# Differential attention layer with a group-routed mixture-of-experts feed-forward block

A Trainium2 kernel in raw Bass, and a series of changes to it. Each change is traced through the code, then its result is given.

The kernel runs in phases: `project` forms queries, keys and values, `attend` runs the differential attention, and `experts` runs the feed-forward part. In `experts` each of four batches passes through NX blocks, four shared and NE routed: TensorE's `up` fills `ps_h`, ACT's `relu` evacuates it, the vector engine or GpSimd forms `M.act`, `high` and `low` split it into two parts, and `down` accumulates into `ps_o`. The two-slot buffers `M.relu`, `M.act`, `M.act_h` and `M.act_l` are reused every second block. Between blocks the engines prepare the next batch: `square`, `mean_square`, the head and row normalisations, and the routing. Every engine has its own instruction stream, and only semaphore counts order them; several of these semaphores start at 2 so that the first two blocks find their slots free.

## The inputs

The reference program's inputs, by name, type and shape:

~~~text
L0_attn_x: float32 [4, 512, 256]
L0_attn_Wq: float32 [256, 256]
L0_attn_Wk: float32 [256, 256]
L0_attn_Wv: float32 [256, 256]
L0_attn_Wo: float32 [256, 256]
L0_attn_lq1: float32 [8]
L0_attn_lk1: float32 [8]
L0_attn_lq2: float32 [8]
L0_attn_lk2: float32 [8]
L0_ffn_router_weight: float32 [16, 256]
L0_ffn_e_bias: float32 [16]
L0_ffn_w_up: float32 [16, 256, 128]
L0_ffn_w_down: float32 [16, 128, 256]
L0_ffn_shared_up: float32 [256, 512]
L0_ffn_shared_down: float32 [512, 256]
~~~

## The kernel

This version passes the check below. Parts that the changes do not touch are left out, as marked.

~~~python
import math
from contextlib import ExitStack
from collections import namedtuple
import concourse.bass as bass
from concourse import mybir
F32 = mybir.dt.float32
F32R = mybir.dt.float32r
BF16 = mybir.dt.bfloat16
ALU = mybir.AluOpType
ACT = mybir.ActivationFunctionType
AX = mybir.AxisListType
P = 128
LAMBDA_INIT = 0.8 - 0.6 * math.exp(-0.3 * 12)
EPS = 1e-5
GROUPS = 4
MASKED = -2.0e38
FAR = -1.0e30
class Shapes:
    pass
class Tensors:
    pass
def named(found):
    return namedtuple("Named", sorted(found))(**found)
def allocator(nc, stack, where, block=""):
    def tensor(name, shape, dt=F32):
        where[name] = stack.enter_context(nc.sbuf_tensor(block + name, list(shape), dt))
    def banks(name, n):
        where[name] = [stack.enter_context(nc.psum_tensor(f"{block}{name}{i}", [P, 512], F32))
                                for i in range(n)]
    def sems(names):
        for name in names.split():
            where[name] = stack.enter_context(nc.semaphore(block + name))
    return tensor, banks, sems
def chained(eng, semaphore, base=0):
    count = [0]
    def link(ins):
        count[0] += 1
        ins.then_inc(semaphore, 1)
        eng.wait_ge(semaphore, base + count[0])
    link.count = count
    return link
def stand(eng, passed):
    eng.sem_inc(passed, 1)
def matmul3(pe, o, w, m, start=True, stop=True):
    pe.matmul(o, w[0], m[1], start=start, stop=False)
    pe.matmul(o, w[1], m[0], start=False, stop=False)
    return pe.matmul(o, w[0], m[0], start=False, stop=stop)
def entries(buf, first, n):
    return buf[:, bass.ds(first, n), :]
def entry(buf, at):
    return entries(buf, at, 1).rearrange("p a s -> p (a s)")
# ... lines 52 to 64 left out
PARTS_STORED = (4 * 2 + 1) * 16
STORED_EARLY = 2
# ... lines 67 to 75 left out
def load_v(sp, K, S, i, j):
    sp.dma_start(K.v_ring[:, j].rearrange("p t h w -> p (t h w)"),
                 S.v[bass.ds(i, 1)].rearrange("g p w -> (g p) w")).then_inc(K.v_loaded[j], 16)
STEP_LOADS = 1 + 4
def project(nc, D, K, S):
    B, T, E, TB, KC, G, HD, VD, VW = D.B, D.T, D.E, D.TB, D.KC, D.G, D.HD, D.VD, D.VW
    made = {}
    with ExitStack() as st:
# ... lines 84 to 102 left out
        w_loaded = [st.enter_context(nc.semaphore(f"w_loaded{n}")) for n in range(4)]
        x_loaded = [st.enter_context(nc.semaphore(f"x_loaded{n}")) for n in range(TB + B - 1)]
# ... lines 105 to 107 left out
        M = named(made)
        LN_STEPS = 2 * TB
        block = st.enter_context(nc.Block())
        @block.sync
        def _(sp):
            for b in range(B):
                for t in range(TB) if b == 0 else (None,):
                    tiles = slice(t, t + 1) if b == 0 else slice(b * TB, (b + 1) * TB)
                    sp.dma_start(M.x[:, tiles], S.x.rearrange("b (t p) e -> p (b t) e", p=P)[:, tiles]
                                 ).then_inc(x_loaded[t if b == 0 else TB - 1 + b], 16)
            def store(b):
                sp.wait_ge(M.ph_ready, 4 * b + 4)
                sp.wait_ge(M.pl_ready, 4 * b + 4 + 4)
                sp.wait_ge(M.v_copied, TB * b + TB + 4)
                store_parts(sp, D, K, S, b)
# ... lines 123 to 132 left out
        def _(act):
# ... lines 134 to 137 left out
            def high(n):
                act.wait_ge(w_loaded[n], 16)
                act.copy(M.w_h[:, n] if n < 3 else K.wo_h[:, :, :], M.w_raw[:, n]).then_inc(M.w_high, 1)
            def spread(b):
                act.wait_ge(M.var_ready, b + 1)
                act.activation(M.std[:, :], M.mv[:, :, 1], ACT.Sqrt, bias=K.eps_col[:, 0:1]
                               ).then_inc(M.std_ready, 1)
            def turned_high(b):
                act.wait_ge(M.xT_turned, b + 2)
                act.wait_ge(M.v_done, b + 1)
                for c in range(KC):
                    act.copy(entry(M.xT_h, KC * (b % 2) + c), M.ps_t[c][:, :]).then_inc(M.xTh_ready, 1)
            def parts_high(b):
                for c in range(4):
                    act.wait_ge(M.qk_done, 4 * b + c + 1)
                    act.activation(entry(K.part_h, 4 * b + c), M.ps_qk[c][:, :], ACT.Copy,
                                   scale=D.SCALE if c < KC else 1.0).then_inc(M.ph_ready, 1)
            def values(b):
                act.wait_ge(M.v_done, b + 3)
                for t in range(TB):
                    act.copy(K.v_stage[:, bass.ds(b, 1), :, t, :, 0:VD].rearrange("p o g h d -> p (o g) h d"),
                             M.ps_v[t // 2][:, (t % 2) * E:(t % 2 + 1) * E].rearrange(
                                 "p (g h d) -> p g h d", g=G, d=VD)).then_inc(M.v_copied, 1)
            act.activation(M.table[:, :], K.eps_col[:, :], ACT.Sqrt).then_inc(M.table_in, 1)
            for n in range(3):
# ... lines 163 to 180 left out
        def _(pool):
# ... lines 182 to 192 left out
            def low(n):
                high_half = M.w_h[:, n] if n < 3 else K.wo_h[:, :, :]
                low_half = M.w_l[:, n] if n < 3 else K.wo_l[:, :, :]
                pool.wait_ge(M.w_high, n + 1)
                pool.tensor_tensor(low_half, M.w_raw[:, n], high_half.bitcast(F32),
                                   ALU.subtract).then_inc(M.w_low, 1)
# ... lines 199 to 215 left out
        def _(dve):
            def x_tile(b, t):
                return entry(M.x, b * TB + t)
            def norm(b):
                for t in range(TB):
                    if isinstance(b, int) and b == 0:
                        dve.wait_ge(x_loaded[t], 16)
                    dve.bn_stats(M.stats[:, t, :], x_tile(b, t)).then_inc(M.dve_step, 1)
                dve.wait_ge(M.dve_step, LN_STEPS * b + TB)
                stand(dve, M.passed)
                for t in range(TB):
                    dve.bn_aggr(M.mv[:, t, :], M.stats[:, t, :]).then_inc(
                        M.var_ready if t == TB - 1 else M.dve_step, 1)
                dve.wait_ge(M.std_ready, b + 1)
                dve.reciprocal(M.rstd[:, :], M.std[:, :]).then_inc(M.dve_step, 1)
                dve.wait_ge(M.dve_step, LN_STEPS * b + 2 * TB)
                dve.wait_ge(M.xT_turned, b + 1)
                for t in range(TB):
                    dve.tensor_scalar(M.xn[:, t, :], x_tile(b, t), M.mv[:, t, 0:1],
                                      M.rstd[:, t:t + 1], ALU.subtract, ALU.mult).then_inc(M.xn_ready, 1)
            def turned_low(b):
                for c in range(KC):
                    dve.wait_ge(M.xTh_ready, KC * b + c + 1)
                    at = KC * (b % 2) + c
                    dve.tensor_tensor(entry(M.xT_l, at), M.ps_t[c][:, :], entry(M.xT_h, at).bitcast(F32),
                                      ALU.subtract).then_inc(M.xTl_ready, 1)
            def parts_low(b):
                for c in range(4):
                    dve.wait_ge(M.ph_ready, 4 * b + c + 1)
                    dve.scalar_tensor_tensor(entry(K.part_l, 4 * b + c), M.ps_qk[c][:, :],
                                             D.SCALE if c < KC else 1.0,
                                             entry(K.part_h, 4 * b + c).bitcast(F32), ALU.mult,
                                             ALU.subtract).then_inc(M.pl_ready, 1)
            norm(0)
# ... lines 250 to 259 left out
            pairs = M.lam_in[:, :, :].rearrange("p (a two) d -> p a two d", two=2)
            link(dve.tensor_tensor(M.lam_pr[:, :, :], pairs[:, :, 0, :], pairs[:, :, 1, :], ALU.mult))
            dve.tensor_reduce(M.lam_sum[:, :], M.lam_pr[:, :, :], AX.X, ALU.add).then_inc(M.lam_dot, 1)
            dve.wait_ge(M.lam_exped, 1)
# ... lines 264 to 266 left out
        def _(pe):
            pe.wait_ge(M.ident_set, 2)
            def turn(b):
                pe.wait_ge(M.xTl_ready, KC * b + KC)
                for t in range(TB):
                    pe.wait_ge(M.xn_ready, TB * b + t + 1)
                    for c in range(KC):
                        ins = pe.transpose(M.ps_t[c][:, t * P:(t + 1) * P],
                                           M.xn[:, t, c * P:(c + 1) * P], K.ident[:, :])
                ins.then_inc(M.xT_turned, 1)
# ... lines 277 to 291 left out
                pe.wait_ge(M.v_copied, 4 * b + 4)
                for t in range(TB):
                    for c in range(KC):
                        ins = matmul3(pe, M.ps_v[t // 2][:, (t % 2) * E:(t % 2 + 1) * E],
                                      [x[:, KC * j + c, t * P:(t + 1) * P] for x in (M.xT_h, M.xT_l)],
                                      [w[:, 2, c, :] for w in (M.w_h, M.w_l)],
                                      start=c == 0, stop=c == KC - 1)
                ins.then_inc(M.v_done, 1)
            def pair(b, last=False):
                for j in range(2):
                    queries_keys(b + j, j)
                    if not (last and j == 1):
                        turn(b + j + 1)
                    values(b + j, j)
            turn(0)
            with pe.Fori(0, B // 2 - 1) as r:
                pair(2 * r)
            pair(B - 2, last=True)
def mix_tensors(D, tensor):
    H = D.G * 2 * D.TB
    tensor("square", [P, H, D.VD])
    tensor("mean_sq", [P, H])
    tensor("head_std", [P, H])
    tensor("head_rstd", [P, H])
    tensor("normed", [P, D.TB, D.E])
    tensor("stats", [P, D.TB, 6])
    tensor("mv", [P, D.TB, 2])
    tensor("std", [P, D.TB])
    tensor("rstd", [P, D.TB])
def heads_T(K, low, c):
    return K.q_ring[:, 0, 2 * low + c, :]
def rows_T(K, b, low, c):
    return K.q_ring[:, bass.ds(1 + b % 2, 1), 2 * low + c, :].rearrange("p o t -> p (o t)")
def square(pool, D, K, M, b):
    heads = entries(K.attn, b * D.G, D.G).rearrange("p g (x d) -> p (g x) d", d=D.VD)
    pool.tensor_tensor(M.square[:, :, :], heads, heads, ALU.mult).then_inc(K.squared, 1)
def head_spread(act, D, K, M, b):
    act.wait_ge(K.mean_ready, b + 1)
    act.activation(M.head_std[:, :], M.mean_sq[:, :], ACT.Sqrt, bias=K.eps_col[:, 0:1],
                   scale=1.0 / D.VD).then_inc(K.head_std_ready, 1)
def heads_high(act, D, K, M, b):
    act.wait_ge(K.heads_turned, b + 1)
    for c in range(D.KC):
        act.copy(heads_T(K, 0, c), M.ps_t[c][:, :]).then_inc(K.aTh_ready, 1)
def spread(act, D, K, M, b):
    act.wait_ge(K.var_ready, b + 1)
    act.activation(M.std[:, :], M.mv[:, :, 1], ACT.Sqrt, bias=K.eps_col[:, 0:1]
                   ).then_inc(K.std_ready, 1)
def rows_high(act, D, K, M, b):
    act.wait_ge(K.rows_turned, b + 2)
    for c in range(D.KC):
        act.copy(rows_T(K, b, 0, c), M.ps_t[c][:, :]).then_inc(K.xTh_ready, 1)
def mean_square(dve, D, K, M, b):
    dve.wait_ge(K.squared, b + 1)
    dve.tensor_reduce(M.mean_sq[:, :], M.square[:, :, :], AX.X, ALU.add).then_inc(K.mean_ready, 1)
def head_scale(dve, D, K, M, b):
    link = chained(dve, K.dve_step, D.MIX_STEPS * b)
    dve.wait_ge(K.head_std_ready, b + 1)
    link(dve.reciprocal(M.head_rstd[:, :], M.head_std[:, :]))
    link(dve.tensor_scalar(M.head_rstd[:, :], M.head_rstd[:, :], 1.0 - LAMBDA_INIT, None, ALU.mult))
def norm_heads(dve, D, K, M, b):
    dve.wait_ge(K.rows_turned, b + 1)
    heads = entries(K.attn, b * D.G, D.G).rearrange("p g (t h d) -> p g t h d", t=D.TB, d=D.VD)
    scale = M.head_rstd[:, :].rearrange("p (g t h) -> p g t h", t=D.TB, h=2)
    for t in range(D.TB):
        dve.tensor_tensor(M.normed[:, t, :].rearrange("p (g h d) -> p g h d", g=D.G, d=D.VD),
                          heads[:, :, t], scale[:, :, t].unsqueeze(3).to_broadcast([P, D.G, 2, D.VD]),
                          ALU.mult).then_inc(K.heads_normed, 1)
def heads_low(dve, D, K, M, b):
    for c in range(D.KC):
        dve.wait_ge(K.aTh_ready, D.KC * b + c + 1)
        dve.tensor_tensor(heads_T(K, 1, c), M.ps_t[c][:, :], heads_T(K, 0, c).bitcast(F32),
                          ALU.subtract).then_inc(K.aTl_ready, 1)
def add_rows(dve, D, K, M, b):
    dve.wait_ge(K.x_loaded, 16 * b + 16)
    dve.wait_ge(K.projected, b + 1)
    for pair in range(2):
        rows = entries(K.x_sb, b * D.TB + 2 * pair, 2).rearrange("p t e -> p (t e)")
        dve.tensor_tensor(rows, rows, M.ps_x[pair][:, :], ALU.add).then_inc(K.dve_step, 1)
def row_stats(dve, D, K, M, b):
    base = D.MIX_STEPS * b + 2
    dve.wait_ge(K.dve_step, base + 2)
    stand(dve, M.passed)
    for t in range(D.TB):
        dve.bn_stats(M.stats[:, t, :], entry(K.x_sb, b * D.TB + t)).then_inc(K.dve_step, 1)
    dve.wait_ge(K.dve_step, base + 2 + D.TB)
    stand(dve, M.passed)
    for t in range(D.TB):
        dve.bn_aggr(M.mv[:, t, :], M.stats[:, t, :]).then_inc(
            K.var_ready if t == D.TB - 1 else K.dve_step, 1)
def norm_rows(dve, D, K, M, b):
    dve.wait_ge(K.std_ready, b + 1)
    dve.reciprocal(M.rstd[:, :], M.std[:, :]).then_inc(K.dve_step, 1)
    dve.wait_ge(K.dve_step, D.MIX_STEPS * b + 4 + 2 * D.TB)
    dve.wait_ge(K.heads_turned, b + 1)
    for t in range(D.TB):
        dve.tensor_scalar(M.normed[:, t, :], entry(K.x_sb, b * D.TB + t), M.mv[:, t, 0:1],
                          M.rstd[:, t:t + 1], ALU.subtract, ALU.mult).then_inc(K.rows_normed, 1)
def rows_low(dve, D, K, M, b):
    for c in range(D.KC):
        dve.wait_ge(K.xTh_ready, D.KC * b + c + 1)
        dve.tensor_tensor(rows_T(K, b, 1, c), M.ps_t[c][:, :], rows_T(K, b, 0, c).bitcast(F32),
                          ALU.subtract).then_inc(K.xTl_ready, 1)
def turn_heads(pe, D, K, M, b):
    pe.wait_ge(K.heads_normed, D.TB * b + D.TB)
    pe.wait_ge(K.y_ready, 2 * b + 2)
    turn(pe, D, K, M, K.heads_turned)
def turn_rows(pe, D, K, M, b):
    pe.wait_ge(K.rows_normed, D.TB * b + D.TB)
    turn(pe, D, K, M, K.rows_turned)
def turn(pe, D, K, M, semaphore):
    for c in range(D.KC):
        for t in range(D.TB):
            ins = pe.transpose(M.ps_t[c][:, t * P:(t + 1) * P],
                               M.normed[:, t, c * P:(c + 1) * P], K.ident[:, :])
    ins.then_inc(semaphore, 1)
# ... lines 408 to 417 left out
def attend(nc, D, K, S):
    T, TB, VD, VW, SH, ROWS, HD, STEPS = D.T, D.TB, D.VD, D.VW, D.SH, D.ROWS, D.HD, D.STEPS
    RING, E, KC, NS, NX = D.RING, D.E, D.KC, D.NS, D.NX
    ROUNDS = STEPS // RING
    made = {}
    with ExitStack() as st:
# ... lines 424 to 429 left out
        tensor("recip", [P, 2, TB, 2, 2])
        tensor("first", [P, TB, 2, VD])
        tensor("second", [P, TB, 2, VD])
        tensor("neg_max", [P, TB, SH])
        tensor("neg_max2", [P, TB, 2, SH], F32R)
        made["ps_s"] = st.enter_context(nc.psum_tensor("ps_s", [P, 2, 2, 512], F32))
# ... lines 436 to 440 left out
        weights_loaded = [st.enter_context(nc.semaphore(f"weights_loaded{j}")) for j in range(2)]
        m_loaded = [st.enter_context(nc.semaphore(f"m_loaded{j}")) for j in range(RING)]
        sems("passed pv_zeroed s_filled exp_done max_filled max_read max_step max_halves m_turned "
             "m_copied weights_high weights_low cut_done pv_stage pv_copied out_turned acc_stored recip_step recip_ready parts_ready mixed")
        M = named(made)
        def chunk(u):
            if u < 2:
                return [(n, 2 * u + n, 0, 0) for n in range(2)]
            if u < 4:
                return [(n, 2 * (u - 2) + n, kb, col) for n in range(2) for kb, col in ((1, 0), (3, 384))]
            return [(s // 2, s, 2, 256 * (s % 2)) for s in range(SH)]
        CHUNKS = 5
        WEIGHT_ROUNDS = NX // RING
        FILLS = [(3, [s]) for s in range(SH)] + [(2, [s]) for s in range(SH)] + [(1, [0, 1]), (1, [2, 3])] \
            + [(0, list(range(SH)))]
        NF = len(FILLS)
        block = st.enter_context(nc.Block())
        @block.sync
        def _(sp):
            def load_weights(n, j):
                sp.wait_ge(M.weights_low, n + 1)
                up, down = M.weights[:, j % 2, 0:E], M.weights[:, j % 2, E:2 * E]
                if isinstance(n, int):
                    sources = S.shared_up[:, n * P:(n + 1) * P], S.shared_down[n * P:(n + 1) * P, :]
                else:
                    e = bass.ds(n - NS, 1)
                    sources = (S.w_up[e].rearrange("o a i -> (o a) i"), S.w_down[e].rearrange("o i e -> (o i) e"))
                sp.dma_start(up.rearrange("p (c i) -> p c i", c=KC), sources[0].rearrange("(c p) i -> p c i", p=P)
                             ).then_inc(weights_loaded[j % 2], 16)
                sp.dma_start(down, sources[1]).then_inc(weights_loaded[j % 2], 16)
            def load_max(i, j):
                sp.wait_ge(M.m_copied, i + 1)
                for s in range(SH):
                    sp.dma_start(K.q_ring[3 * ROWS:3 * ROWS + 2, j, s, :].bitcast(F32),
                                 M.m_rows[s::SH, j % 2, :].bitcast(F32)).then_inc(m_loaded[j], 16)
# ... lines 476 to 507 left out
        def _(pool):
# ... lines 509 to 512 left out
            def split_low(n, j):
                at = entry(K.ffn_h, n), entry(K.ffn_l, n)
                pool.wait_ge(M.weights_high, n + 1)
                pool.tensor_tensor(at[1], M.weights[:, j % 2, :], at[0].bitcast(F32), ALU.subtract
                                   ).then_inc(M.weights_low, 1)
            def cut(view):
                pool.affine_select(out=view, in_=view, pattern=[[0, SH], [1, P]], compare_op=ALU.is_ge,
                                   fill=0.0, base=0, channel_multiplier=-1).then_inc(M.cut_done, 1)
            def mix(i, j):
# ... lines 522 to 524 left out
                for n, o in enumerate((M.first, M.second)):
                    pool.tensor_tensor(o[:, :, :, :], pv[:, :, :, n, 0:VD],
                                       M.recip[:, j % 2, :, :, n].unsqueeze(3).to_broadcast([P, TB, 2, VD]),
                                       ALU.mult).then_inc(M.parts_ready, 1)
                pool.wait_ge(M.parts_ready, 2 * i + 2)
                pool.tensor_tensor(entry(K.attn, i), M.first[:, :, :, :].rearrange("p t h d -> p (t h d)"),
# ... lines 531 to 568 left out
            def exp(i, u, parity):
                act.wait_ge(M.s_filled, CHUNKS * i + u + 1)
                act.wait_ge(M.pv_stage, 3 * i + u // 2 + 1)
                act.activation(M.probs[:, u], M.ps_s[:, parity], ACT.Exp).then_inc(M.exp_done, 1)
            def copy_max(i, j):
                act.wait_ge(M.m_turned, i + 1)
                act.copy(M.m_rows[:, j % 2, :], M.ps_turn[0][0:2 * SH, :]).then_inc(M.m_copied, 1)
            def copy_pv(i):
                act.wait_ge(M.pv_stage, 3 * i + 3 + 3)
                act.wait_ge(M.out_turned, i + 1)
                act.copy(M.pv_copy[:, :], M.ps_pv[0][:, :]).then_inc(M.pv_copied, 1)
            def split_high(n, j):
                turn = n // 2 if isinstance(n, int) else r_turns[0] * (RING // 2) + j // 2
                act.wait_ge(weights_loaded[j % 2], 32 * (turn + 1))
                act.copy(entry(K.ffn_h, n), M.weights[:, j % 2, :]).then_inc(M.weights_high, 1)
# ... lines 584 to 616 left out
        def _(dve):
# ... lines 618 to 620 left out
            def reduce(i, j, f, first=False):
# ... lines 622 to 625 left out
                dve.tensor_reduce(M.neg_max[:, tile, heads[0]:heads[-1] + 1],
                                  M.ps_m[(NF * j + f) % 2][:, 0:len(heads) * (tile + 1) * P]
                                  .rearrange("p (s k) -> p s k", s=len(heads)),
                                  AX.X, ALU.max, negate=True).then_inc(M.max_read, 1)
            def halves(i, first=False):
                dve.wait_ge(M.max_read, NF * i + NF + 2)
                if not first:
# ... lines 633 to 638 left out
            def store(i, j):
# ... lines 640 to 650 left out
                odd = r.rearrange("p t h two -> p (t h) two")[:, :, 1]
                dve.tensor_scalar(odd, odd, K.neg_lam[:, 0:1], None, ALU.mult).then_inc(M.recip_ready, 1)
            def step(i, j, first=False, last=False):
                ahead = not (last and j >= RING - 2)
# ... lines 655 to 686 left out
        def _(pe):
# ... lines 688 to 713 left out
            def turn_max(i):
                pe.wait_ge(M.max_halves, i + 1)
                for t in range(TB):
                    ins = pe.transpose(M.ps_turn[0][0:2 * SH, t * P:(t + 1) * P],
                                       M.neg_max2[:, t].bitcast(F32).rearrange("p h s -> p (h s)"),
                                       K.ident[:, :])
                ins.then_inc(M.m_turned, 1)
# ... lines 721 to 735 left out
            def turn_out(i):
                pe.wait_ge(M.pv_copied, i + 2)
                for t in range(TB):
                    ins = pe.transpose(M.ps_turn[0][:, t * P:(t + 1) * P],
                                       M.pv_copy[:, t * P:(t + 1) * P], K.ident[:, :])
                ins.then_inc(M.out_turned, 1)
            def step(i, j, first=False, last=False):
# ... lines 743 to 745 left out
                def more(*fills):
                    if ahead:
                        for f in fills:
                            maxima(i + 2, (j + 2) % RING, f)
# ... lines 750 to 780 left out
                more(9, 10)
                if last and j == 2:
                    project_heads(pe, D, K, M, 0)
            for i in range(2):
# ... lines 785 to 802 left out
def experts(nc, D, K, S):
    B, T, E, TB, KC, G, VD, NE, NX, NS = D.B, D.T, D.E, D.TB, D.KC, D.G, D.VD, D.NE, D.NX, D.NS
    GS = NE // GROUPS
    made = {}
    with ExitStack() as st:
# ... lines 808 to 834 left out
        weight_loaded = [st.enter_context(nc.semaphore(f"weight_loaded{j}")) for j in range(4)]
        sems("passed order_set rw_turned rw_high rw_low rw_zeroed "
             "logits_done logits_copied logits_turned scored comb_ready comb_turned comb_stored "
             "up_done relu_done weighted act_done high_done low_done down_done out_copied out_turned y_stored")
        M = named(made)
        def later(what, b, n, last):
            if n < NX:
                what(b, n)
            elif not last:
                what(b + 1, n - NX)
        def activate(eng, b, n):
            k = NX * b + n
            if n < NS:
                eng.wait_ge(M.relu_done, k + 1 + 2)
                eng.wait_ge(M.low_done, k + 1)
                left = M.relu[:, n % 2, :]
            else:
                eng.wait_ge(M.weighted, NE * b + n - NS + 1 + 4)
                left = M.act[:, n % 2, :]
            eng.tensor_tensor(M.act[:, n % 2, :], left, M.relu[:, n % 2, :], ALU.mult
                              ).then_inc(M.act_done, 1)
        def low(eng, b, n):
            k = NX * b + n
            eng.wait_ge(M.high_done, k + 1 + 2)
            eng.wait_ge(M.down_done, k + 1)
            eng.tensor_tensor(M.act_l[:, n % 2, :], M.act[:, n % 2, :], M.act_h[:, n % 2, :].bitcast(F32),
                              ALU.subtract).then_inc(M.low_done, 1)
        block = st.enter_context(nc.Block())
        @block.sync
        def _(sp):
            def store_comb(b):
                sp.wait_ge(K.comb_copied, b + 2)
                sp.dma_start(S.comb[:, bass.ds(b * T, T)], M.combT[:, :]).then_inc(M.comb_stored, 16)
                sp.wait_ge(M.comb_stored, 16 * b + 32)
                stand(sp, M.passed)
            def load_weight(b, e):
                sp.wait_ge(M.weighted, NE * b + e + 1)
                sp.dma_start(M.weight[:, e % 4, :],
                             S.comb[e:e + 1, bass.ds(b * T, T)].rearrange("o t -> (o t)").partition_broadcast(P)
                             ).then_inc(weight_loaded[e % 4], 16)
            def store_out(b, pair):
                sp.wait_ge(K.y_ready, 2 * b + pair + 1 + 4)
                sp.dma_start(S.out.rearrange("b (t p) e -> p (b t) e", p=P)[:, bass.ds(b * TB + 2 * pair, 2), :],
                             M.y[:, pair]).then_inc(M.y_stored, 16)
            store_comb(0)
            def batch(b, first=False, last=False):
                for e in range(NE):
                    load_weight(b, e)
                    if e == 4 and not first:
                        store_out(b - 1, 0)
                        store_out(b - 1, 1)
                if not last:
                    store_comb(b + 1)
            batch(0, first=True)
            with sp.Fori(1, B - 1) as b:
                batch(b)
            batch(B - 1, last=True)
            store_out(B - 1, 0)
            store_out(B - 1, 1)
            sp.wait_ge(M.y_stored, 16 * 2 * B + 16)
        @block.gpsimd
        def _(pool):
            pool.sem_inc(M.weighted, 4)
            pool.sem_inc(M.y_stored, 16)
            pool.sem_inc(M.comb_turned, 1)
            pool.sem_inc(M.comb_stored, 16)
            pool.sem_inc(M.relu_done, 2)
            pool.sem_inc(M.out_copied, KC)
            def weigh(b, n):
                e = n - NS
                k = NX * b + n
                pool.wait_ge(M.relu_done, k + 1 + 2)
                pool.wait_ge(weight_loaded[e % 4], 16 * ((NE // 4) * b + e // 4 + 1))
                pool.wait_ge(M.low_done, k + 1)
                pool.tensor_tensor(M.act[:, n % 2, :], M.relu[:, n % 2, :], M.weight[:, e % 4, :],
                                   ALU.mult).then_inc(M.weighted, 1)
            pool.memset(M.rw_h[:, :, :].bitcast(F32), 0.0).then_inc(M.rw_zeroed, 1)
            pool.memset(M.rw_l[:, :, :].bitcast(F32), 0.0).then_inc(M.rw_zeroed, 1)
            for e in range(NE):
                pool.memset(M.order[:, e:e + 1], float(NE - e)).then_inc(M.order_set, 1)
            def next_square(b):
                pool.wait_ge(K.mean_ready, b + 1)
                square(pool, D, K, M, b + 1)
            def shared(b):
                activate(pool, b, 0)
                for n in range(NS):
                    if n + 1 < NS:
                        activate(pool, b, n + 1)
                    low(pool, b, n)
                    if n == 1:
                        next_square(b)
            def batch(b, first=False, last=False):
                if first:
                    shared(b)
                elif not last:
                    next_square(b)
                for n in range(NS, NX):
                    weigh(b, n)
            batch(0, first=True)
            with pool.Fori(1, B - 1) as b:
                batch(b)
            batch(B - 1, last=True)
        @block.scalar
        def _(act):
            act.sem_inc(M.low_done, 2)
            act.sem_inc(M.down_done, 2)
            act.sem_inc(M.act_done, 2)
            act.sem_inc(M.out_turned, 2)
            def copy_logits(b):
                act.wait_ge(M.logits_done, b + 1)
                act.copy(M.logitsT[:, :], M.ps_x[0][0:NE, :]).then_inc(M.logits_copied, 1)
            def score(b):
                act.wait_ge(M.logits_turned, b + 1)
                act.activation(M.score[:, :, :].rearrange("p t e -> p (t e)"),
                               M.ps_x[1][:, 0:TB * NE], ACT.Sigmoid).then_inc(M.scored, 1)
            def copy_comb(b):
                act.wait_ge(M.comb_turned, b + 2)
                act.wait_ge(M.comb_stored, 16 * b + 16)
                act.copy(M.combT[:, :], M.ps_x[0][0:NE, :]).then_inc(K.comb_copied, 1)
            def relu(b, n):
                k = NX * b + n
                act.wait_ge(M.up_done, k + 1)
                act.wait_ge(M.act_done, k + 1)
                act.activation(M.relu[:, n % 2, :], M.ps_h[n % 2][:, :], ACT.Relu).then_inc(M.relu_done, 1)
            def high(b, n):
                k = NX * b + n
                act.wait_ge(M.act_done, k + 1 + 2)
                act.wait_ge(M.down_done, k + 1)
                act.copy(M.act_h[:, n % 2, :], M.act[:, n % 2, :]).then_inc(M.high_done, 1)
            def copy_out(b):
                act.wait_ge(M.down_done, NX * b + NX + 2)
                act.wait_ge(M.out_turned, 2 * b + 2)
                for c in range(KC):
                    act.copy(M.outT[:, c, :], M.ps_o[c][:, :]).then_inc(M.out_copied, 1)
# ... lines 969 to 977 left out
            def batch(b, first=False, last=False):
                for n in range(NX):
                    later(relu, b, n + 2, last)
                    later(high, b, n + 1, last)
                    if first and n == 2:
                        copy_comb(0)
                        head_spread(act, D, K, M, 1)
                    if not last:
                        if n == 1 and not first:
                            head_spread(act, D, K, M, b + 1)
                        if n == 4:
                            heads_high(act, D, K, M, b + 1)
                        if n == 8:
                            spread(act, D, K, M, b + 1)
                        if n == 10:
                            rows_high(act, D, K, M, b + 1)
                        if n == 11:
                            copy_logits(b + 1)
                        if n == 12:
                            score(b + 1)
                        if n == 19:
                            copy_comb(b + 1)
                copy_out(b)
# ... lines 1001 to 1005 left out
        def _(dve):
            STEPS = D.MIX_STEPS
            def over(x, n):
                return x[:, :].unsqueeze(2).to_broadcast([P, TB, n])
            def top(link, vals, n, hot):
                key = M.top_key[:, :, 0:n]
                link(dve.tensor_reduce(M.top_val[:, :], vals, AX.X, ALU.max))
                link(dve.tensor_tensor(key, vals, over(M.top_val, n), ALU.is_equal))
                link(dve.tensor_tensor(key, key, M.order[:, 0:n].unsqueeze(1).to_broadcast([P, TB, n]), ALU.mult))
                link(dve.tensor_reduce(M.top_val[:, :], key, AX.X, ALU.max))
                link(dve.tensor_tensor(hot, key, over(M.top_val, n), ALU.is_equal))
            def top_one(link, vals, n, hot):
                top(link, vals, n, hot)
                link(dve.scalar_tensor_tensor(vals, hot, FAR, vals, ALU.mult, ALU.add))
            def top_other(link, vals, n, hot, both):
                top(link, vals, n, hot)
                link(dve.tensor_tensor(both, both, hot, ALU.add))
            def route(b, part):
# ... lines 1024 to 1027 left out
                if part == 0:
# ... lines 1029 to 1037 left out
                    link(dve.tensor_copy(M.group_mask[:, :, :], M.group_score[:, :, :]))
                elif part == 1:
                    top_one(link, M.group_mask[:, :, :], GROUPS, groups[0])
                elif part == 2:
                    top_other(link, M.group_mask[:, :, :], GROUPS, groups[1], groups[0])
                    link(dve.tensor_tensor(
                        M.biased[:, :, :].rearrange("p t (g k) -> p t g k", g=GROUPS),
                        M.biased[:, :, :].rearrange("p t (g k) -> p t g k", g=GROUPS),
                        groups[0].unsqueeze(3).to_broadcast([P, TB, GROUPS, GS]), ALU.mult))
                elif part == 3:
                    top_one(link, M.biased[:, :, :], NE, chosen)
                elif part == 4:
                    top_other(link, M.biased[:, :, :], NE, other, chosen)
                else:
                    link(dve.tensor_tensor(chosen, chosen, M.score[:, :, :], ALU.mult))
                    link(dve.tensor_reduce(M.top_val[:, :], chosen, AX.X, ALU.add))
                    link(dve.tensor_scalar(M.top_val[:, :], M.top_val[:, :], 1e-20, None, ALU.add))
                    link(dve.reciprocal(M.top_val[:, :], M.top_val[:, :]))
                    dve.wait_ge(M.comb_turned, b + 1)
                    dve.tensor_tensor(M.comb[:, :, :], chosen, over(M.top_val, NE), ALU.mult
                                      ).then_inc(M.comb_ready, 1)
            def add_out(b, pair):
                dve.wait_ge(M.out_turned, 2 * b + pair + 1 + 2)
                dve.wait_ge(M.y_stored, 32 * b + 16)
                rows = entries(K.x_sb, b * TB + 2 * pair, 2)
                dve.tensor_tensor(M.y[:, pair].rearrange("p t e -> p (t e)"),
                                  rows.rearrange("p t e -> p (t e)"), M.ps_t[pair][:, :], ALU.add
                                  ).then_inc(K.y_ready, 1)
            dve.sem_inc(M.high_done, 2)
            dve.wait_ge(M.rw_high, 1)
            dve.tensor_tensor(M.rw_l[:, :, 0:NE], M.ps_x[0][:, 0:KC * NE].rearrange("p (c e) -> p c e", c=KC),
                              M.rw_h[:, :, 0:NE].bitcast(F32), ALU.subtract).then_inc(M.rw_low, 1)
            dve.wait_ge(M.order_set, NE)
            dve.wait_ge(K.router_loaded, 32)
            for part in range(6):
                route(0, part)
            def batch(b, first=False, last=False):
                for n in range(NX):
                    if not (first and n + 1 < NS):
                        later(lambda b, n: low(dve, b, n), b, n + 1, last)
                    if not (first and n + 2 < NS):
                        later(lambda b, n: activate(dve, b, n), b, n + 2, last)
                    if n in (1, 2) and not first:
                        add_out(b - 1, n - 1)
                    if not last:
                        if n == 0:
                            mean_square(dve, D, K, M, b + 1)
                        if n == 2:
                            head_scale(dve, D, K, M, b + 1)
                        if n == 3:
                            norm_heads(dve, D, K, M, b + 1)
                        if n == 4:
                            heads_low(dve, D, K, M, b + 1)
                        if n == 6:
                            add_rows(dve, D, K, M, b + 1)
                        if n == 7:
                            row_stats(dve, D, K, M, b + 1)
                        if n == 9:
                            norm_rows(dve, D, K, M, b + 1)
                        if n == 10:
                            rows_low(dve, D, K, M, b + 1)
                        if 13 <= n < 19:
                            route(b + 1, n - 13)
            batch(0, first=True)
            with dve.Fori(1, B - 1) as b:
                batch(b)
            batch(B - 1, last=True)
            add_out(B - 1, 0)
            add_out(B - 1, 1)
        @block.tensor
        def _(pe):
            def logits(b):
                pe.wait_ge(K.xTl_ready, KC * b + KC)
                pe.wait_ge(K.var_ready, b + 1)
                for c in range(KC):
# ... lines 1113 to 1116 left out
            def turn_logits(b):
                pe.wait_ge(M.logits_copied, b + 1)
                stand(pe, M.passed)
                for t in range(TB):
                    ins = pe.transpose(M.ps_x[1][:, t * NE:(t + 1) * NE],
                                       M.logitsT[:, t * P:(t + 1) * P], K.ident[0:NE, 0:NE])
                ins.then_inc(M.logits_turned, 1)
            def turn_comb(b):
                pe.wait_ge(M.comb_ready, b + 1)
                for t in range(TB):
                    ins = pe.transpose(M.ps_x[0][0:NE, t * P:(t + 1) * P], M.comb[:, t, :], K.ident[:, :])
                ins.then_inc(M.comb_turned, 1)
            def up(b, n):
                pe.wait_ge(M.relu_done, NX * b + n + 1)
                for c in range(KC):
                    ins = matmul3(pe, M.ps_h[n % 2][:, :], [w[:, n, c * P:(c + 1) * P] for w in (K.ffn_h, K.ffn_l)],
                                  [rows_T(K, b, low, c) for low in range(2)],
                                  start=c == 0, stop=c == KC - 1)
                ins.then_inc(M.up_done, 1)
            def down(b, n):
                if n == 0:
                    pe.wait_ge(M.out_copied, KC * b + KC)
                pe.wait_ge(M.low_done, NX * b + n + 1 + 2)
                for c in range(KC):
                    ins = matmul3(pe, M.ps_o[c][:, :],
                                  [w[:, n, E + c * P:E + (c + 1) * P] for w in (K.ffn_h, K.ffn_l)],
                                  [a[:, n % 2, :] for a in (M.act_h, M.act_l)],
                                  start=n == 0, stop=n == NX - 1)
                ins.then_inc(M.down_done, 1)
            def turn_out(b, pair):
# ... lines 1147 to 1163 left out
            def batch(b, first=False, last=False):
                for n in range(NX):
                    later(up, b, n + 2, last)
                    if not first and n < 2:
                        turn_out(b - 1, n)
                    if first and n == 3:
                        turn_comb(0)
                    if not last:
                        if n == 4:
                            turn_heads(pe, D, K, M, b + 1)
                        if n == 6:
                            project_heads(pe, D, K, M, b + 1)
                        if n == 10:
                            turn_rows(pe, D, K, M, b + 1)
                        if n == 11:
                            logits(b + 1)
                        if n == 12:
                            turn_logits(b + 1)
                        if n == 19:
                            turn_comb(b + 1)
                    down(b, n)
# ... lines 1185 to 1190 left out
def layer_kernel(nc, x, wq, wk, wv, wo, lq1, lk1, lq2, lk2, router_w, e_bias, w_up, w_down,
                 shared_up, shared_down, out):
    D, S = Shapes(), Tensors()
    kept = {}
    D.B, D.T, D.E = x.shape
    D.HD = lq1.shape[0]
    D.VD = 2 * D.HD
    D.VW = D.VD + 1
    D.KC = D.E // P
    D.TB = D.T // P
# ... lines 1201 to 1203 left out
    D.STEPS = D.B * D.G
    D.NE = router_w.shape[0]
    D.NS = shared_up.shape[1] // P
    D.NX = D.NS + D.NE
    D.SCALE = D.HD ** -0.5
    assert D.KC == 2 and D.TB == 4 and D.ROWS == 32 and w_up.shape[2] == P and D.STEPS % 4 == 0 and D.NS == 4 and D.B == 4
    S.x, S.wq, S.wk, S.wv, S.wo, S.lq1, S.lk1, S.lq2, S.lk2 = x, wq, wk, wv, wo, lq1, lk1, lq2, lk2
    S.router_w, S.e_bias, S.w_up, S.w_down = router_w, e_bias, w_up, w_down
# ... lines 1212 to 1214 left out
    S.q = nc.dram_tensor("q_halves", [D.STEPS, D.SH, D.HD, 3, D.T], F32R, kind="Internal").ap()
    S.k = nc.dram_tensor("k_halves", [D.STEPS, D.SH, D.HD, 3, D.T], F32R, kind="Internal").ap()
    S.v = nc.dram_tensor("values", [D.STEPS, P, D.TB * 2 * D.VW], F32, kind="Internal").ap()
    S.comb = nc.dram_tensor("comb_rows", [D.NE, D.B * D.T], F32, kind="Internal").ap()
    with ExitStack() as ctx:
# ... lines 1220 to 1228 left out
        with ExitStack() as attention:
# ... lines 1230 to 1240 left out
            for name in ("x_loaded squared mean_ready head_std_ready dve_step heads_normed heads_turned "
                         "aTh_ready aTl_ready projected var_ready std_ready rows_normed rows_turned "
                         "xTh_ready xTl_ready y_ready comb_copied router_loaded").split():
                kept[name] = attention.enter_context(nc.semaphore("mix_" + name))
            tensor("rw_raw", [D.NE, D.E])
            tensor("bias", [P, D.NE])
            kept["parts_stored"] = attention.enter_context(nc.semaphore("parts_stored"))
            for name in ("kq_loaded", "v_loaded"):
                kept[name] = [attention.enter_context(nc.semaphore(f"{name}{j}")) for j in range(D.RING)]
            K = named(kept)
# ... lines 1251 to 1253 left out
_INS = ['L0_attn_x', 'L0_attn_Wq', 'L0_attn_Wk', 'L0_attn_Wv', 'L0_attn_Wo', 'L0_attn_lq1', 'L0_attn_lk1',
        'L0_attn_lq2', 'L0_attn_lk2', 'L0_ffn_router_weight', 'L0_ffn_e_bias', 'L0_ffn_w_up',
        'L0_ffn_w_down', 'L0_ffn_shared_up', 'L0_ffn_shared_down']
def kernel(**inputs):
# ... lines 1258 to 1263 left out
    for name in _INS:
        a = _np.ascontiguousarray(inputs[name])
        arrays[f"in_{name}_dram"] = a
        args.append(nc.dram_tensor(f"in_{name}_dram", a.shape, _mybir.dt.from_np(a.dtype), kind="ExternalInput").ap())
    shape = inputs['L0_attn_x'].shape
    out = nc.dram_tensor("out_0_dram", shape, _mybir.dt.float32, kind="ExternalOutput").ap()
# ... lines 1270 to 1273 left out
~~~

## The check

Each version is built for the chip and then run in the instruction-level simulator with its race detector on. The run must end, and the outputs must be finite and agree with the reference within bounds. A version can fail by a data race (a PSUM bank conflict among them), a semaphore race, a deadlock, NaN or inf, wrong values, a read of memory that it has not written, or a refusal by the build. The simulator fills memory that was never written with NaN and refuses most reads of bytes that still belong to an earlier tile.

## Change 1, to the kernel above

~~~diff
--- before.py
+++ after.py
@@ -1075,8 +1075,8 @@
                 for n in range(NX):
                     if not (first and n + 1 < NS):
                         later(lambda b, n: low(dve, b, n), b, n + 1, last)
-                    if not (first and n + 2 < NS):
-                        later(lambda b, n: activate(dve, b, n), b, n + 2, last)
+                    if NS <= n + 2 < NX:
+                        activate(dve, b, n + 2)
                     if n in (1, 2) and not first:
                         add_out(b - 1, n - 1)
                     if not last:
~~~

The vector engine's loop in `experts` now calls `activate` only for blocks `NS` to `NX - 1` of its own batch, and no longer for a batch's first `NS` blocks. Two things are to be checked: whether every block of every batch still has one engine that issues its `activate`, and whether `act_done` still reaches each count that `relu` and `high` wait for.

In batch 0 GpSimd's `shared(b)` issues `activate` for blocks 0 to 3, and the vector engine's new `if NS <= n + 2 < NX:` covers blocks 4 to NX - 1. In later batches GpSimd runs only `next_square` and `weigh`, because `shared(b)` stands under `if first:`. The removed `later` call carried `n + 2` past NX into `b + 1` and served blocks 2 and 3 at n 0 and 1. Blocks 0 to 3 of batches 1 to 3 now have no engine that issues their `activate`.

`act_done` starts at 2 and batch 0 adds NX, so it rests at NX + 2. At n = NX - 1 ACT runs `relu` for block 1 of batch 1, which needs NX + 2 and passes. Then `high` for block 0 of batch 1 needs `k + 1 + 2`, which is NX + 3. The next increment in any queue is the vector engine's `activate` for block 4 of batch 1, behind its `low` for block 0. That `low` needs `high_done` at NX + 3; it holds NX + 2, and the next to raise it is the parked `high`. ACT and the vector engine wait on each other for good.

Verdict: it deadlocks.

Result: the version deadlocked.

~~~text
DeadlockException: Deadlock detected!
simulate(): machine quiescent with 13 timeline(s) still parked — deadlock:
  Core 0: ACT waits for DVE, DVE waits for ACT.
  The program has branches, so an instruction said to be still to come may never run.
  Core 0: ACT is stuck at I-5186 (EventSemaphore, just before kernel.py:963): experts_act_done (Sem210) is 22 and must be >= 23. DVE I-5876 (TensorTensor, kernel.py:854) would add 1, but comes 20 instructions after I-5818, where DVE is stuck; 31 more instructions would add to it.
  Core 0: DVE is stuck at I-5818 (EventSemaphore, just before kernel.py:860): experts_high_done (Sem211) is 22 and must be >= 23. ACT I-5187 (TensorCopy, kernel.py:963) would add 1, but comes 1 instruction after I-5186, where ACT is stuck; 39 more instructions would add to it.
[cut]
~~~

## Change 2, to the kernel above

~~~diff
--- before.py
+++ after.py
@@ -322,9 +322,14 @@
     return K.q_ring[:, 0, 2 * low + c, :]
 def rows_T(K, b, low, c):
     return K.q_ring[:, bass.ds(1 + b % 2, 1), 2 * low + c, :].rearrange("p o t -> p (o t)")
-def square(pool, D, K, M, b):
-    heads = entries(K.attn, b * D.G, D.G).rearrange("p g (x d) -> p (g x) d", d=D.VD)
-    pool.tensor_tensor(M.square[:, :, :], heads, heads, ALU.mult).then_inc(K.squared, 1)
+def tiles_of(D, halves):
+    return [t for h in halves for t in range(h * D.TB // 2, (h + 1) * D.TB // 2)]
+def square(pool, D, K, M, b, halves=(0, 1)):
+    n = D.G // 2
+    for h in halves:
+        heads = entries(K.attn, b * D.G + h * n, n).rearrange("p g (x d) -> p (g x) d", d=D.VD)
+        x = M.square.shape[1] // 2
+        pool.tensor_tensor(M.square[:, h * x:(h + 1) * x, :], heads, heads, ALU.mult).then_inc(K.squared, 1)
 def head_spread(act, D, K, M, b):
     act.wait_ge(K.mean_ready, b + 1)
     act.activation(M.head_std[:, :], M.mean_sq[:, :], ACT.Sqrt, bias=K.eps_col[:, 0:1],
@@ -342,7 +347,7 @@
     for c in range(D.KC):
         act.copy(rows_T(K, b, 0, c), M.ps_t[c][:, :]).then_inc(K.xTh_ready, 1)
 def mean_square(dve, D, K, M, b):
-    dve.wait_ge(K.squared, b + 1)
+    dve.wait_ge(K.squared, 2 * b + 2)
     dve.tensor_reduce(M.mean_sq[:, :], M.square[:, :, :], AX.X, ALU.add).then_inc(K.mean_ready, 1)
 def head_scale(dve, D, K, M, b):
     link = chained(dve, K.dve_step, D.MIX_STEPS * b)
~~~

`square` is split into two instructions over halves of a batch's heads, each raising `squared`, and `mean_square` waits for `2 * b + 2`; an uncalled helper `tiles_of` is added. Two things are to be checked: whether the two halves of `M.square` together hold all heads in the order `mean_sq` expects, and whether every caller of `square` raises `squared` exactly twice per batch.

`M.square` has `H = D.G * 2 * D.TB` rows of VD values, and an entry of `K.attn` holds 2 * TB vectors. Half h reads G // 2 entries from `b * D.G + h * n`, which are G * TB vectors, and writes the G * TB rows from `h * x`. `norm_heads` splits E, which is 256, as G by 2 by VD, so G is a power of two and, above 1, halves evenly. Each vector lands in the row where one whole instruction would put it, and `tensor_reduce` fills `mean_sq` in that order.

The printed call `square(pool, D, K, M, b + 1)` names no `halves`, and as the parameter is new, no unchanged line can pass it. The default gives two increments per batch, so batches 0 to b bring `squared` to exactly 2 * b + 2. A following batch cannot fill that count early: `pool.wait_ge(K.mean_ready, b + 1)` stands ahead of both its halves, and `mean_square` of batch b raises `mean_ready` only once it has read. The reduction therefore reads two finished halves, with no write beside it.

Verdict: it passes the check.

Result: the version passed the check.

## Change 3, to the kernel above

~~~diff
--- before.py
+++ after.py
@@ -912,22 +912,18 @@
             pool.memset(M.rw_l[:, :, :].bitcast(F32), 0.0).then_inc(M.rw_zeroed, 1)
             for e in range(NE):
                 pool.memset(M.order[:, e:e + 1], float(NE - e)).then_inc(M.order_set, 1)
-            def next_square(b):
-                pool.wait_ge(K.mean_ready, b + 1)
-                square(pool, D, K, M, b + 1)
             def shared(b):
                 activate(pool, b, 0)
                 for n in range(NS):
                     if n + 1 < NS:
                         activate(pool, b, n + 1)
                     low(pool, b, n)
-                    if n == 1:
-                        next_square(b)
             def batch(b, first=False, last=False):
                 if first:
                     shared(b)
-                elif not last:
-                    next_square(b)
+                if not last:
+                    pool.wait_ge(K.mean_ready, b + 1)
+                    square(pool, D, K, M, b + 1)
                 for n in range(NS, NX):
                     weigh(b, n)
             batch(0, first=True)
~~~

In the first batch, GpSimd now issues the next batch's `square` after all of `shared` rather than inside it, while later batches keep their order. Two things are to be checked: whether `shared` can finish in the first batch without any step that waits, directly or indirectly, on that `square`, and whether the wait on `mean_ready` still keeps `M.square` from being overwritten before `mean_square` has read it.

In batch 0 three more instructions now stand ahead of `square`: `activate` of block 3 and `low` of blocks 2 and 3. Their semaphores all start at 2. The `activate` needs `relu_done` at 6 and `low_done` at 4, so `relu` of block 3 and `low` of block 1. The two `low` calls need `high` of blocks 2 and 3 and `down` of blocks 0 and 1. ACT issues that `relu` at n = 1 and `high` of block 3 at n = 2, ahead of `head_spread(act, D, K, M, 1)`. TensorE issues `down` of block 1 at n = 1, long before `turn_heads` at n = 4. The vector engine is parked in `mean_square` at n = 0, but it supplies these counts only with the earlier `dve.sem_inc(M.high_done, 2)`. So `shared` finishes without the `square`.

`pool.wait_ge(K.mean_ready, b + 1)` still stands directly ahead of `square` on GpSimd's queue. `mean_square` of batch b raises that count when its `tensor_reduce` has read `M.square`, so the write follows the read. `squared` rises once per batch, and the read for b + 1 waits for b + 2.

Verdict: it passes the check.

Result: the version passed the check.

## Change 4, on top of change 2

~~~diff
--- before.py
+++ after.py
@@ -322,8 +322,6 @@
     return K.q_ring[:, 0, 2 * low + c, :]
 def rows_T(K, b, low, c):
     return K.q_ring[:, bass.ds(1 + b % 2, 1), 2 * low + c, :].rearrange("p o t -> p (o t)")
-def tiles_of(D, halves):
-    return [t for h in halves for t in range(h * D.TB // 2, (h + 1) * D.TB // 2)]
 def square(pool, D, K, M, b, halves=(0, 1)):
     n = D.G // 2
     for h in halves:
@@ -917,22 +915,27 @@
             pool.memset(M.rw_l[:, :, :].bitcast(F32), 0.0).then_inc(M.rw_zeroed, 1)
             for e in range(NE):
                 pool.memset(M.order[:, e:e + 1], float(NE - e)).then_inc(M.order_set, 1)
-            def next_square(b):
+            def next_square(b, half):
                 pool.wait_ge(K.mean_ready, b + 1)
-                square(pool, D, K, M, b + 1)
+                square(pool, D, K, M, b + 1, halves=(half,))
             def shared(b):
                 activate(pool, b, 0)
                 for n in range(NS):
                     if n + 1 < NS:
                         activate(pool, b, n + 1)
                     low(pool, b, n)
-                    if n == 1:
-                        next_square(b)
+                    if n < 2:
+                        next_square(b, n)
             def batch(b, first=False, last=False):
                 if first:
                     shared(b)
-                elif not last:
-                    next_square(b)
+                else:
+                    for n in range(NS):
+                        if n < 2 and not last:
+                            next_square(b, n)
+                        if n == 0:
+                            pool.wait_ge(M.act_done, NX * b + 2)
+                        activate(pool, b, n)
                 for n in range(NS, NX):
                     weigh(b, n)
             batch(0, first=True)
@@ -1080,8 +1083,8 @@
                 for n in range(NX):
                     if not (first and n + 1 < NS):
                         later(lambda b, n: low(dve, b, n), b, n + 1, last)
-                    if not (first and n + 2 < NS):
-                        later(lambda b, n: activate(dve, b, n), b, n + 2, last)
+                    if NS <= n + 2 < NX:
+                        activate(dve, b, n + 2)
                     if n in (1, 2) and not first:
                         add_out(b - 1, n - 1)
                     if not last:
~~~

GpSimd takes over the shared blocks' `activate` calls in later batches, issues `square` in separate halves between shared blocks, and the unused `tiles_of` goes. Two things are to be checked: whether the wait on `act_done` keeps its increments in block order across both engines, and whether GpSimd's in-order queue of `next_square`, `activate` and `weigh` forms no cycle with the vector engine's `low` and `mean_square`.

Ahead of batch b, `act_done` counts its starting 2 plus NX per earlier batch. `pool.wait_ge(M.act_done, NX * b + 2)` therefore holds block 0 until the vector engine has finished the previous batch's last `activate`. GpSimd's four calls follow on one queue, which the Trainium skill's page on TensorE calls strict FIFO per Q7. In later batches the vector engine's block 4 stands at n = 2 behind `low` of block 3; that needs `high` of block 3, which waits for NX * b + 6, all four GpSimd increments. In batch 0 block 4's wait on `weighted` needs `weigh` of block 4, which follows `shared` on GpSimd's queue. Increments rise in block order.

GpSimd's `next_square` waits for `mean_ready` at b + 1, raised by `mean_square` one batch earlier. Between the halves, `activate` of block 0 needs only `relu` of its own block and, from batch b - 1, `low` and the vector engine's last `activate`. In later batches `mean_square` for b + 1 stands behind `low` of block 1, whose `activate` comes right after the second half. Blocks 2 and 3 need `low` of blocks 0 and 1, both ahead of `mean_square`, and `mean_square` needs no `weigh` of batch b. `squared` reaches its 2 * b + 4, and no circle closes.

Verdict: it passes the check.

Result: the version passed the check.

## Change 5, on top of change 4

~~~diff
--- before.py
+++ after.py
@@ -345,7 +345,7 @@
     for c in range(D.KC):
         act.copy(rows_T(K, b, 0, c), M.ps_t[c][:, :]).then_inc(K.xTh_ready, 1)
 def mean_square(dve, D, K, M, b):
-    dve.wait_ge(K.squared, 2 * b + 2)
+    dve.wait_ge(K.squared, b + 1)
     dve.tensor_reduce(M.mean_sq[:, :], M.square[:, :, :], AX.X, ALU.add).then_inc(K.mean_ready, 1)
 def head_scale(dve, D, K, M, b):
     link = chained(dve, K.dve_step, D.MIX_STEPS * b)
~~~

`mean_square` now waits for `squared` to reach `b + 1` instead of `2 * b + 2`, while `square` still raises it once per half. Two things are to be checked: whether `next_square` cannot write `M.square` for a following batch while `mean_square` reads it, and whether a `squared` count of `b + 1` means that both halves of batch `b` are in `M.square`.

`next_square(b, half)` runs `pool.wait_ge(K.mean_ready, b + 1)` ahead of each half that it writes for batch b + 1. That count comes from the `tensor_reduce` in `mean_square` for batch b, raised when the read is done. A following batch's writes stand behind the read of the batch before, so this place holds.

`square` runs `.then_inc(K.squared, 1)` once per half, so each batch adds 2. `next_square` serves batches 1 to 3, so counts 1 and 2 belong to batch 0, and batch 1's halves bring 3 and 4. In `batch(0, first=True)` the vector engine skips `low` and `activate` at n = 0 and goes straight to `mean_square(dve, D, K, M, b + 1)`. Its `dve.wait_ge(K.squared, b + 1)` asks for 2, which batch 0 alone has supplied. GpSimd meanwhile must pass `low` of blocks 0 and 1 around the two halves of batch 1. Nothing orders the `tensor_reduce` after either write of `M.square`, from the first half on. The read races with both, and a chip could sum the wrong values too.

Verdict: it fails with a data race.

Result: the version failed with a data race.

~~~text
RaceCondition: Single-core race (core 0)
READ(experts_square) without proper synchronization with prior op WRITE(experts_square) which is Pool instruction #288, but this READ is only synchronized with Pool instructions through #285.
Prior Instruction I-4747 :  PL TensorTensor wait:S[mix_mean_ready]>=1 out=[dt.float32@experts_square_set:[[1024, 128], [1, 512]]] in=[dt.float32@attn_set+1024:[[4096, 128], [1, 512]], dt.float32@attn_set+1024:[[4096, 128], [1, 512]]] op=AluOpType.mult  update:S[mix_squared]++1
Current Instruction I-5668 : DVE TensorReduce wait:S[mix_squared]>=2 out=[dt.float32@experts_mean_sq_set:[[64, 128], [1, 64]]] in=[dt.float32@experts_square_set:[[1024, 128], [16, 64], [1, 16]]] op=AluOpType.add axis=AxisListType.X  update:S[mix_mean_ready]++1
~~~
